# A change to a kernel

A Trainium2 kernel in raw Bass for eight cores. Each change is traced through the code before it is run; then its result is given, and at the end why.

## The inputs

The reference program's inputs, by name, type and shape, before any split over the cores:

~~~text
x: float32 [8, 256, 256]
ctx_2048: float32 [8, 1601, 256]
mask_BxS2_ff1: float32 [8, 1601]
L0_xattn_ln_w: float32 [256]
L0_xattn_ln_b: float32 [256]
L0_xattn_wq: float32 [2048, 256]
L0_xattn_wq_scale: float32 []
L0_xattn_q_in_scale: float32 [256]
L0_xattn_wqx: float32 [2048, 256]
L0_xattn_wqx_scale: float32 []
L0_xattn_qx_in_scale: float32 [256]
L0_xattn_wk: float32 [1024, 256]
L0_xattn_wk_scale: float32 []
L0_xattn_k_in_scale: float32 [256]
L0_xattn_wv: float32 [1024, 256]
L0_xattn_wv_scale: float32 []
L0_xattn_v_in_scale: float32 [256]
L0_xattn_w_kv_x: float32 [2048, 256]
L0_xattn_qln_w: float32 [128]
L0_xattn_qln_b: float32 [128]
L0_xattn_kln_w: float32 [128]
L0_xattn_kln_b: float32 [128]
L0_xattn_qxln_w: float32 [128]
L0_xattn_qxln_b: float32 [128]
L0_xattn_kxln_w: float32 [128]
L0_xattn_kxln_b: float32 [128]
L0_xattn_wproj: float32 [256, 4096]
L0_xattn_proj_w_scale: float32 []
L0_xattn_proj_in_scale: float32 []
L0_xattn_proj_smooth: float32 [4096]
L0_ffn_factors: float32 [8, 256, 256]
L0_ffn_bias: float32 [256]
L1_xattn_Wq: float32 [256, 256]
L1_xattn_bq: float32 [256]
L1_xattn_Wk: float32 [256, 256]
L1_xattn_bk: float32 [256]
L1_xattn_Wv: float32 [256, 256]
L1_xattn_bv: float32 [256]
L1_xattn_Wqf: float32 [64, 16]
L1_xattn_Wkf: float32 [64, 16]
L1_xattn_Wo: float32 [256, 256]
L1_xattn_bo: float32 [256]
L1_ffn_W_syn: float32 [1024, 256]
L1_ffn_b_syn: float32 [1024]
L1_ffn_W_out: float32 [256, 1024]
L1_ffn_b_out: float32 [256]
L1_ffn_gamma: float32 [256]
L1_ffn_beta: float32 [256]
~~~

## The kernel

This version passes the check below. Parts that the changes do not touch are left out, as marked.

~~~python
from contextlib import ExitStack
import concourse.bass as bass
from concourse import mybir
F32 = mybir.dt.float32
BF16 = mybir.dt.bfloat16
F16 = mybir.dt.float16
U16 = mybir.dt.uint16
U32 = mybir.dt.uint32
I32 = mybir.dt.int32
ALU = mybir.AluOpType
ACT = mybir.ActivationFunctionType
AX = mybir.AxisListType
CORES, P = 8, 128
S, H, T = 256, 256, 1601
NG, HPG, D = 8, 2, 128
ST, KC = S // P, H // P
# ... lines 17 to 20 left out
UNITS = 1 + HPG * ST
STEPS = NG * UNITS
TP = TT * P
WCOLS = (2 * HPG + 4) * D
WMAIN, WPROJ = KC * WCOLS, 2 * HPG * H
# ... lines 26 to 32 left out
LH, LD, LF = 16, 16, 64
VW = LD + 1
N = 1024
TOPK = int(N * (1.0 - 0.9))
TOPK_ROUNDS = -(-TOPK // 8)
VALUE_BITS = 31
SCALAR_BITS = 23
WARM, BUSY, LAST_ROUNDS = 6, [3, 3, 1, 1, 3], range(5, VALUE_BITS - SCALAR_BITS)
# ... lines 41 to 56 left out
def flat(ap):
    return ap.rearrange("p a b -> p (a b)")
def tile_rows(t):
    return P if t < TT - 1 else TAIL
class Seen:
    def __init__(self):
        self.n = {}
    def next(self, sem, by=1):
        self.n[id(sem)] = self.n.get(id(sem), 0) + by
        return self.n[id(sem)]
    def uses(self, sem):
        return self.next(sem) - 1
def build(nc, x, ctx_t, mask, wg, wp, cols, rows, ident_in, gamma, beta, factors, w_small, wf, wsyn, wout, bv_rows, out):
    es = ExitStack()
    with es:
# ... lines 72 to 75 left out
        def sem(name):
            return es.enter_context(nc.semaphore(name))
        ident, ones = sb("ident", [P, P]), sb("ones", [P, P])
# ... lines 79 to 87 left out
        b_syn_rows = sb("b_syn_rows", [P, N])
# ... lines 89 to 101 left out
        bd_sb = sb("bd_sb", [P, 2, 8 * LF])
# ... lines 103 to 115 left out
        proj_scale = sb("proj_scale", [P, NG])
        xres = sb("xres", [P, 3, ST, H])
        xn = sb("xn", [P, ST, H])
        xT_space = sb("xT_space", [P, KC * S])
        xT = xT_space[:].rearrange("p (k s) -> p k s", k=KC)
        bnst, mv = sb("bnst", [P, ST, 6]), sb("mv", [P, ST, 2])
        vare, rstd = sb("vare", [P, ST]), sb("rstd", [P, ST])
# ... lines 123 to 127 left out
        w16p = [sb(f"w16p{j}", [P, 2, WPROJ], F16) for j in range(2)]
# ... lines 129 to 146 left out
        fbf, fm = sb("fbf", [P, 2, S], BF16), sb("fm", [P, 2, S], BF16)
        fsum = xT_space[:, 0:S]
        kvT = xT_space[:, S:2 * S]
        catT = sb("catT", [P, 2, 2 * HPG, S], F16)
# ... lines 151 to 162 left out
        syn_sb = w16m[0][:].rearrange("p a n -> p (a n)").bitcast(F32).rearrange("p (k n) -> p k n", k=KC)
        wout_sb = w16m[1][:].rearrange("p a n -> p (a n)").bitcast(F32).rearrange("p (c h) -> p c h", h=H)
        small_sb = wraw[0][:, 0:2 * KC * H].rearrange("p (m k h) -> p m k h", m=2, k=KC)
        fac_sb = wraw[1][:, 0:KC * H].rearrange("p (k h) -> p k h", k=KC)
        wdump = b_syn_rows[:].bitcast(BF16)
        gammav = wraw[0][:, 2 * KC * H:2 * KC * H + H]
        betav = wraw[0][:, 2 * KC * H + H:2 * KC * H + 2 * H]
        ffn_bias_rows, bo_rows = [wraw[0][:, 2 * KC * H + n * H:2 * KC * H + (n + 1) * H] for n in (2, 3)]
        b_out_rows = bvv
        facs = nat[:, 0:8 * KC * H].rearrange("p (r n) -> p r n", r=8)
        tern = [[kx16[:, 0].rearrange("p a n -> p (a n)").bitcast(F32)[:, 0:N],
                 v32[:, 0].rearrange("p t d -> p (t d)")[:, 0:N]], [nat[:, n * N:n * N + N] for n in range(2)]]
        magnitudes = kx16[:, 0].rearrange("p a n -> p (a n)")[:, 0:2 * N].bitcast(BF16)
# ... lines 176 to 181 stand in the diff
        den = sb("den", [P, ST * LH])
        m8 = sb("m8", [P, 8])
        bound = sb("bound", [P, 1])
        bound_bits = bound[:].bitcast(U16)
        lead, lead_next = sb("lead", [P, 1]), sb("lead_next", [P, 1])
        keys = zw[:, 0, :].bitcast(I32)
        count, step = sb("count", [P, 2]), sb("step", [P, 2])
        compared = [early[:, 24 * S:24 * S + N // 2].bitcast(BF16), pT_self[:].rearrange("p h t s -> p (h t s)")[:, 0:N // 2].bitcast(BF16)]
        yout = xn
        pS = ps("pS", [P, 4, 512])
        pT = [ps(f"pT{i}", [P, 512]) for i in range(2)]
        pO = ps("pO", [P, 512])
        pM = ps("pM", [P, 512])
        pS_all = pS[:, :, :].rearrange("p a b -> p (a b)")
        early_in, small_in, late_in = sem("early_in"), sem("small_in"), sem("late_in")
        ctx_in = [sem(f"ctx_in{k}") for k in range(KC)]
        bd_in, mask_in, syn_in, fac_in, out_sent = sem("bd_in"), sem("mask_in"), sem("syn_in"), sem("fac_in"), sem("out_sent")
        raw_in = [sem(f"raw{j}_in") for j in range(2)]
        NEARLY, NLATE = 3, 7
        pool_ok = sem("pool_ok")
        s_full, sc_full, s_free = sem("s_full"), sem("sc_full"), sem("s_free")
        t_full, t_free = [sem(f"t{i}_full") for i in range(2)], [sem(f"t{i}_free") for i in range(2)]
        kv_full, lv_full, o_full, r_full, o_free = sem("kv_full"), sem("lv_full"), sem("o_full"), sem("r_full"), sem("o_free")
        f_full, f_free = sem("f_full"), sem("f_free")
        m_full, p_full, m_free, x_free = sem("m_full"), sem("p_full"), sem("m_free"), sem("x_free")
        xvar_ready, xrstd_ready, xn_ready = sem("xvar_ready"), sem("xrstd_ready"), sem("xn_ready")
        xT_ready, xs_ready, xq_ready = sem("xT_ready"), sem("xs_ready"), sem("xq_ready")
        lsquares_ready, lsquares_full, ltop_ready, lroot_ready = [sem(n) for n in ("lsquares_ready", "lsquares_full", "ltop_ready", "lroot_ready")]
        ctx_top_ready, ctx_top_full, tops_ready, tops_full = [sem(n) for n in ("ctx_top_ready", "ctx_top_full", "tops_ready", "tops_full")]
        ctx_scaled, ctx_hi, ctx_ready = sem("ctx_scaled"), sem("ctx_hi"), sem("ctx_ready")
        small_ready, lscale_ready, ln16_ready = sem("small_ready"), sem("lscale_ready"), sem("ln16_ready")
        lk_ready, lkf_ready, lkf_used, lv_ready = sem("lk_ready"), sem("lkf_ready"), sem("lkf_used"), sem("lv_ready")
        w_scaled, w_hi, w_made, w_used = sem("w_scaled"), sem("w_hi"), sem("w_made"), sem("w_used")
        squares_ready, squares_full, wtop_ready = sem("squares_ready"), sem("squares_full"), sem("wtop_ready")
        nat_in, var_ready, norm_ready = sem("nat_in"), sem("var_ready"), sem("norm_ready")
        staged, lo_made = sem("staged"), sem("lo_made")
        max_ready, exp_done, p_ready = sem("max_ready"), sem("exp_done"), sem("p_ready")
        fq_in, fq_ready, cat_ready = sem("fq_in"), sem("fq_ready"), sem("cat_ready")
        diag_ready = sem("diag_ready")
        abs_ready, abs_scaled, fac_ready = sem("abs_ready"), sem("abs_scaled"), sem("fac_ready")
# ... lines 222 to 227 stand in the diff
        def operand(j, n):
            if n < 13:
                lo, w = [(0, 512), (512, 512), (1024, 256)][n - 10]
                return [qk16[:, j, a, lo:lo + w] for a in range(2)], w
            lo, w = 512 * (n - 13), 512 if n < 16 else P
            return [kx16[:, j, a, lo:lo + w] for a in range(2)], w
        def chunks(u):
            return [(0, 4), (4, 8)] if u == 0 else [(lo, min(lo + 4, TT)) for lo in range(0, TT, 4)]
        def turned(u, c):
            if u == 0:
                return pT[c % 2][:], flat(pT_self[:, c])
# ... lines 239 to 284 left out
        def _(sp_):
            def load_package(p):
                if p >= 2:
                    sp_.wait_ge(w_made, p - 1)
# ... lines 289 to 292 left out
            for dst, src in [(xres[:, 0, :, :], x.rearrange("(s p) h -> p s h", p=P)), (colv[:], cols), (ident[:], ident_in)]:
                sp_.dma_start(dst, src).then_inc(early_in, 16)
# ... lines 295 to 297 left out
            for dst, src in [(bvv[:], bv_rows), (mask_sb[:], mask)]:
                sp_.dma_start(dst, src).then_inc(mask_in, 16)
            for p in range(1, PACKAGES):
                load_package(p)
            sp_.wait_ge(w_used, NG)
            sp_.dma_start(syn_sb, wsyn).then_inc(syn_in, 16)
            sp_.dma_start(wout_sb, wout).then_inc(syn_in, 16)
            for n, m in enumerate((0, 3)):
                sp_.dma_start(small_sb[:, n, :, :], w_small[:, m, :, :]).then_inc(late_in, 16)
            sp_.dma_start(gammav, gamma).then_inc(late_in, 16)
            sp_.dma_start(betav, beta).then_inc(late_in, 16)
            sp_.dma_start(wraw[0][:, 2 * KC * H + 2 * H:2 * KC * H + 4 * H], rows[:, 0:2 * H]).then_inc(late_in, 16)
            sp_.dma_start(b_out_rows[:], rows[:, 2 * H:3 * H]).then_inc(late_in, 16)
            sp_.dma_start(b_syn_rows[:], rows[:, 3 * H:3 * H + N]).then_inc(late_in, 16)
            sp_.wait_ge(lo_made, 7 * NG)
# ... lines 313 to 318 left out
        def _(pool):
            seen = Seen()
            def x_rsqrt(s0=0, s1=ST):
                pool.wait_ge(xvar_ready, seen.next(xvar_ready))
                pool.tensor_tensor(vare[:, s0:s1], mv[:, s0:s1, 1], eps_col[:, s0:s1], ALU.add)
                pool.drain()
                pool.tensor_tensor(rstd[:, s0:s1], vare[:, s0:s1], half_col[:, s0:s1], ALU.pow).then_inc(xrstd_ready, 1)
            def normalise(batch):
                rows_, stats, n = [(nat[:, 0:ST * 5 * D].rearrange("p (r d) -> p r d", d=D), mv_q, ST * 5),
                                   (kn[:, 0:BATCH_A], mv_k[:, 0:BATCH_A], BATCH_A),
                                   (kn[:, BATCH_A:TT], mv_k[:, BATCH_A:TT], TT - BATCH_A)][batch]
                pool.wait_ge(var_ready, seen.next(var_ready))
# ... lines 331 to 335 left out
                pool.tensor_tensor(rows_, rows_, rstd_n[:, 0:n].unsqueeze(2).to_broadcast([P, n, D]), ALU.mult).then_inc(norm_ready, 1)
            def low_part(j, n):
                pool.wait_ge(staged, seen.next(staged))
                k = seen.n[id(staged)] - 1
                o, w = operand(j, n)
                pool.tensor_tensor(o[1], stage[:, k % 2, 0:w], o[0], ALU.subtract).then_inc(lo_made, 1)
            def round_outputs():
                k = seen.next(fq_ready) - 1
                g, h = divmod(k, 4)
                pool.wait_ge(fq_ready, k + 1)
                pool.tensor_tensor(fsum, fbf[:, k % 2, :], fm[:, k % 2, :], ALU.add)
                pool.drain()
                pool.tensor_tensor(catT[:, g % 2, h, :], fsum, fm[:, k % 2, :], ALU.subtract).then_inc(cat_ready, 1)
                pool.drain()
            def bound_by_bits():
                pool.memset(lead[:], 0.5 - 2.0 ** -(SCALAR_BITS + 1))
                pool.drain().then_inc(bound_ready, 1)
                for n in range(SCALAR_BITS):
# ... lines 354 to 356 left out
                    pool.tensor_scalar(lead[:], count[:, 0:1], N - 2 * TOPK + 1.0, lead_next[:], ALU.is_le, ALU.add).then_inc(bound_ready, 1)
# ... lines 358 to 377 left out
            normalise(1)
            low_part(0, 11)
            normalise(2)
            low_part(0, 13)
            for U in range(STEPS + 2):
# ... lines 383 to 389 stand in the diff
                    normalise(0)
                for slot in range(4):
                    for n, g in items_at(U, slot):
                        if n >= 10:
                            low_part(g % 2, n)
                if r == 4:
                    for _ in outputs_done:
                        round_outputs()
                if r == 2 and more:
                    normalise(1)
                if r == 3 and more:
                    normalise(2)
            for _ in range(2):
                for s in range(ST):
                    x_rsqrt(s, s + 1)
# ... lines 405 to 415 stand in the diff
        def _(act):
            seen = Seen()
            def copy(o, i, scale=1.0):
                return act.activation(o, i, ACT.Copy, scale=scale)
            def item(n, G, slot=0):
                j = G % 2
                bank, free = item_bank(slot, n)
                act.wait_ge(m_full, seen.next(m_full))
                if n < 2:
                    copy(flat(qn[:, n, 0:2, :]), bank[:, 0:256], gsp[:, j, 0:1])
                    i = copy(flat(qn[:, n, 2:4, :]), bank[:, 256:512], gsp[:, j, 1:2])
                    i.then_inc(free, 1)
                elif n == 2:
                    kv_ = bank.rearrange("p (s c) -> p s c", s=ST)
                    copy(qn[:, :, 4, :], kv_[:, :, 0:D], gsp[:, j, 2:3])
                    copy(v32[:, G % VALUES, TT:TT + ST, :], kv_[:, :, D:2 * D]).then_inc(free, 1)
                elif n < 10:
# ... lines 433 to 436 left out
                    copy(v32[0:m, G % VALUES, t:t + k, :], kv_[:, :, D:2 * D]).then_inc(free, 1)
                else:
# ... lines 439 to 443 left out
                    act.activation(stage[:, k % 2, 0:w], bank[:, 0:w], ACT.Identity, bias=ln16[:, 4 + c:5 + c],
                                   scale=ln16[:, c:c + 1]).then_inc(free, 1)
# ... lines 446 to 450 left out
            def weight_squares(p, cols):
# ... lines 452 to 455 left out
                for c in cols:
                    if c < 2 and p < NG:
                        part = [main[:, :, 0:6 * D], main[:, :, 6 * D:8 * D]][c]
# ... lines 459 to 466 left out
            def exps(U):
# ... lines 468 to 476 left out
                i.then_inc(s_free, 1)
                act.drain().then_inc(exp_done, 1)
            def take_turned(U, which):
                u = U % UNITS
                for c in range(len(chunks(u))):
                    if c // 2 == which:
                        full = seen.next(t_full[c % 2])
                        if not turned_by_vector(c):
                            src, dst = turned(u, c)
                            act.wait_ge(t_full[c % 2], full)
                            copy(dst, src).then_inc(t_free[c % 2], 1)
            def outputs(U, late):
                for g, h in finished_at(U, late):
                    k = seen.next(o_full) - 1
                    act.wait_ge(o_full, k + 1)
                    if k >= 2:
                        act.wait_ge(fq_ready, k - 1)
                    if h < 2:
                        copy(fq[:, k % 2, :], pO[:, 0:S], cat_scale[:, g, h:h + 1]).then_inc(o_free, 1)
# ... lines 496 to 498 left out
            def ternary(w, which, stages):
                inverse = absum[:, 2 + which:3 + which]
                work = [(ACT.Identity, dict(scale=inverse, bias=round_cols[:, 0:1])), (ACT.Identity, dict(bias=round_cols[:, 1:2])),
                        (ACT.Sign, {})]
                for n in stages:
                    func, kw = work[n]
                    for half in range(2):
                        dst = tern[which][half]
                        act.activation(dst, dst if n else w[:, half * N:half * N + N], func, **kw)
                    act.drain()
                if stages[-1] == len(work) - 1:
                    act.sem_inc(tern_made, 1)
            def x_transposed():
                for s in range(ST):
                    act.wait_ge(t_full[s], seen.next(t_full[s]))
                    copy(xT[:, :, s * P:s * P + P], pT[s][:, 0:KC * P].rearrange("p (k s) -> p k s", k=KC)).then_inc(t_free[s], 1)
# ... lines 515 to 517 left out
            for h in range(8):
                act.dma_start(bd_sb[LD * h:LD * h + LD, :, LF * h:LF * h + LF], wf).then_inc(bd_in, 16)
# ... lines 520 to 525 left out
            act.wait_ge(t_full[0], seen.next(t_full[0]))
# ... lines 527 to 536 left out
            for c in range(4):
                act.wait_ge(s_full, seen.next(s_full))
# ... lines 539 to 542 left out
                i.then_inc(s_free, 1)
# ... lines 544 to 548 left out
            for t in range(TT + 2):
                if t < TT:
# ... lines 551 to 554 left out
                    act.activation(lkfb[t % 2][0:m, :].rearrange("p (o r n) -> p r o n", o=KC, r=4),
                                   pS[0:m, :, 0:S].rearrange("p r (o n) -> p r o n", o=KC), ACT.Relu).then_inc(f_free, 1)
# ... lines 557 to 572 left out
            for U in range(STEPS + 1):
                G, r = divmod(U, UNITS)
                turns = 0 < U <= STEPS
# ... lines 576 to 580 left out
                if U < STEPS and r not in EXPS_LATE:
                    exps(U)
                for n, g in items_at(U, 1):
                    item(n, g, 1)
                if U < STEPS and r in EXPS_LATE:
                    exps(U)
# ... lines 587 to 593 stand in the diff
                if 0 < U < STEPS:
                    take_turned(U - 1, 1)
                for n, g in items_at(U, 3):
                    item(n, g, 3)
                if r in (1, 2) and G + 3 < PACKAGES:
                    weight_squares(G + 3, [[0], [1, 2]][r - 1])
                if G == NG - 1 and r == 1:
                    act.wait_ge(syn_in, 16 * 2)
                    for n, w in enumerate((syn_sb, wout_sb)):
# ... lines 603 to 609 stand in the diff
            ternary(flat(wout_sb), 1, [2])
            x_transposed()
            for o in range(KC):
# ... lines 613 to 622 stand in the diff
            for n in range(SCALAR_BITS):
                act.wait_ge(bound_ready, n + 1)
                act.activation(compared[0], keys, ACT.Sign, bias=lead[:], scale=-(2.0 ** -(SCALAR_BITS - n)), accum_out=count[:, 0:1])
                act.drain().then_inc(counted, 1)
            for f in range(4):
                act.wait_ge(t_full[f % 2], seen.next(t_full[f % 2]))
                s = 1 - f // 2
                act.activation(hidT[:, 4 * (f % 2):4 * (f % 2) + 4, s * P:s * P + P],
                               pT[f % 2][:].rearrange("p (c s) -> p c s", c=4), ACT.Relu).then_inc(t_free[f % 2], 1)
                act.drain().then_inc(hidT_ready, 1)
        @block.tensor
        def _(pe):
            seen = Seen()
            turned_at = {}
            def reuse(free):
                before = seen.uses(free)
                if before:
                    pe.wait_ge(free, before)
            def product(o, pairs, first=True, last=True, lax=False):
                for n, (a, b) in enumerate(pairs):
                    i = pe.matmul(o, a, b, start=first and n == 0, stop=last and n == len(pairs) - 1, skip_group_check=lax)
                return i
# ... lines 645 to 652 left out
            def item(n, G, slot=0, in_use=False):
# ... lines 654 to 656 left out
                if n == 0:
                    pe.wait_ge(w_made, G + 1)
                if n in (10, 13, 15):
                    pe.wait_ge(norm_ready, 3 * G + {10: 1, 13: 2, 15: 3}[n])
                bank, free = item_bank(slot, n)
                if in_use:
                    pe.wait_ge(s_free, seen.n[id(s_free)])
# ... lines 664 to 734 left out
            def outputs(U, late):
                for g, h, part, after in outputs_at(U):
# ... lines 737 to 748 left out
                    else:
                        tiles = {HALF[0]: range(0, TT // 2), HALF[1]: range(TT // 2, TT)}.get(part, range(TT))
                        i = product(pO[:, s0 * P:s1 * P], [(v32[0:tile_rows(t), g % VALUES, t, :],
                                                            pT_cross[0:tile_rows(t), h - 2, t, s0 * P:s1 * P])
                                                           for t in tiles], first=part != HALF[1], last=part != HALF[0])
                        if part not in (HALF[0], TILE[0]):
                            pe.wait_ge(diag_ready, 2 * HPG * g + 2 * (h - 2) + ST)
                            for s in range(ST):
                                i = pe.matmul(pO[:, S + s * P:S + s * P + P], ones[:], diag[:, 2 * (h - 2) + s, :], start=True, stop=True,
                                              skip_group_check=True)
                    if part not in (HALF[0], TILE[0]):
                        i.then_inc(o_full, 1)
            def project(g):
                pe.wait_ge(cat_ready, 4 * (g + 1))
                pe.wait_ge(w_made, g + 3)
                reuse(m_free)
                wp_ = w16p[g % 2][:].rearrange("p a (c h) -> p a c h", h=H)
                for s in range(ST):
# ... lines 767 to 772 stand in the diff
                for _ in range(n):
                    pe.matmul(pS[:, 3, :] if bank is None else bank, ident[:], bd_sb[:, 1, :], start=True, stop=True)
            def turn_tiles(ready):
                for s in range(ST):
                    pe.wait_ge(ready, seen.next(ready))
                    reuse(t_free[s])
# ... lines 779 to 790 stand in the diff
            pe.matmul(pM[:, 0:2], ones[:], lsquares[:], start=True, stop=True).then_inc(lsquares_full, 1)
            pe.wait_ge(xn_ready, seen.next(xn_ready))
            turn_x(xn)
            pe.wait_ge(ctx_top_ready, 1)
            pe.matmul(pO[:, 0:1], ones[:], wmax[:, 0, 0:1], start=True, stop=True).then_inc(ctx_top_full, 1)
            pe.wait_ge(bd_in, 16 * 8)
            stay_busy(WARM)
            pe.wait_ge(small_ready, 1)
            for c in range(4):
                if seen.next(s_free) > 2:
                    pe.wait_ge(s_free, c - 1)
                n = min(512, T - 512 * c)
                pe.wait_ge(ctx_ready, min(c, 2) + 1)
                for o in range(KC):
                    i = product(pS[:, 2 * (c % 2) + o, 0:n], [ab for k in range(KC) for ab in three(
                        [small16[:, a, 0, k, o * P:o * P + P] for a in range(2)], [ctx16[:, a, k, 512 * c:512 * c + n] for a in range(2)])])
                i.then_inc(s_full, 1)
            pe.wait_ge(tops_ready, 1)
            pe.matmul(pM[:, 0:16], ones[:], wmax[:, 2:4, :].rearrange("p k c -> p (k c)"), start=True, stop=True).then_inc(tops_full, 1)
# ... lines 810 to 860 left out
            for U in range(STEPS + 1):
# ... lines 862 to 875 left out
                if U in (0, 2):
                    stay_busy(2, pT[1][:], t_free[1])
                for n, g in items_at(U, 2):
                    item(n, g, 2, in_use=r != 0 and U < STEPS)
                if 0 < U < STEPS:
                    turn(U - 1, 1)
                if r == 4 and 1 <= G < NG - 1:
                    project(G - 1)
                for n, g in items_at(U, 3):
                    item(n, g, 3)
                if U == 0:
                    turn_key_values()
                if G == NG - 1 and r == 2:
                    pe.wait_ge(abs_ready, 1)
# ... lines 890 to 899 stand in the diff
            stay_busy(BUSY[1])
            turn_tiles(xn_ready)
            reuse(s_free)
            seen.next(s_free)
            for s in range(ST):
                pe.wait_ge(xT_ready, seen.next(xT_ready))
                for o in range(KC):
                    i = product(pS[:, 2 + o, s * P:s * P + P], [(small_sb[:, 0, k, o * P:o * P + P], xT[:, k, s * P:s * P + P]) for k in range(KC)])
# ... lines 908 to 920 stand in the diff
            reuse(s_free)
            for s in range(ST):
# ... lines 923 to 930 stand in the diff
            turn_tiles(xn_ready)
            pe.wait_ge(syn_ready, 1)
            reuse(s_free)
# ... lines 934 to 941 stand in the diff
                    stay_busy(2 if n == 0 and k < TOPK_ROUNDS - 1 else 1)
                for f in range(2):
                    pe.wait_ge(hid_ready, 2 * n + f + 1)
                    reuse(t_free[f])
                    for c in range(4):
                        i = pe.transpose(pT[f][:, c * P:c * P + P], zw[:, s, (4 * f + c) * P:(4 * f + c + 1) * P], ident[:])
                    i.then_inc(t_full[f], 1)
                pe.wait_ge(wout_ready, 1)
                bank, free = [(pO, o_free), (pM, m_free)][n]
                reuse(free)
                y = bank[:, 0:H]
                for c in range(N // P):
                    if c % 4 == 0:
                        pe.wait_ge(hidT_ready, 2 * n + c // 4 + 1)
                    i = pe.matmul(y, hidT[:, c, s * P:s * P + P], wout_sb[:, c, :], start=(c == 0), stop=(c == N // P - 1))
                i.then_inc(y_full, 1)
        @block.vector
        def _(dve):
            seen = Seen()
            def ts(o, i, s1, op0, s2=None, op1=None):
                if op1 is None:
                    return dve.tensor_scalar(o, i, s1, None, op0)
                return dve.tensor_scalar(o, i, s1, s2, op0, op1)
            def statistics_x(src):
# ... lines 966 to 970 left out
                dve.drain().then_inc(xvar_ready, 1)
# ... lines 972 to 974 left out
            def apply_x(src, dst):
                dve.wait_ge(xrstd_ready, seen.next(xrstd_ready))
# ... lines 977 to 1019 left out
            def split_weights(p, piece=None, hi_by_scalar=False, last=True):
# ... lines 1021 to 1031 left out
                if last:
                    dve.drain().then_inc(w_made, 1)
            def statistics(batch):
                rows_, st, m_ = [([qn[:, s, h, :] for s in range(ST) for h in range(5)], bnst_q, mv_q),
                                 ([kn[:, t, :] for t in range(BATCH_A)], bnst_k[:, 0:BATCH_A], mv_k[:, 0:BATCH_A]),
                                 ([kn[:, t, :] for t in range(BATCH_A, TT)], bnst_k[:, BATCH_A:TT], mv_k[:, BATCH_A:TT])][batch]
                dve.wait_ge(nat_in, seen.next(nat_in))
# ... lines 1039 to 1054 left out
            def probabilities(U):
# ... lines 1056 to 1060 left out
                if u == 0:
                    for v in range(n):
                        part = xp[:, b, v * S:v * S + S]
                        i = ts(part, part, rinv[:, b, v:v + 1], ALU.mult)
                    i.then_inc(p_ready, 1)
                else:
                    if U > UNITS:
                        dve.wait_ge(o_full, 4 * (U // UNITS - 1) + (u - 1) // 2 + 3)
                    ts(diag[:, u - 1, :], ident[:], rinv[:, b, 0:1], ALU.mult).then_inc(diag_ready, 1)
            def take_turned(U, which):
                u = U % UNITS
                for c in range(len(chunks(u))):
                    if c // 2 == which:
                        full = seen.next(t_full[c % 2])
                        if turned_by_vector(c):
                            src, dst = turned(u, c)
                            dve.wait_ge(t_full[c % 2], full)
                            dve.tensor_copy(dst, src).then_inc(t_free[c % 2], 1)
            def exponents(dst, src):
                ts(dst.bitcast(U16), src.bitcast(U16), 0x7F80, ALU.bitwise_and)
                dve.drain()
                return ts(dst, dst, 2.0 ** -6, ALU.max, 1.5 * 2.0 ** 20, ALU.mult)
            def quantise(U, late):
                for g, h in finished_at(U, late):
                    k = seen.next(fq_in) - 1
                    dve.wait_ge(fq_in, k + 1)
                    if h >= 2:
                        dve.tensor_tensor(fq[:, k % 2, :], pO[:, S:2 * S], fraw[:, k % 2, :], ALU.mult).then_inc(o_free, 1)
                        dve.drain()
                    if k >= 2:
# ... lines 1091 to 1097 stand in the diff
                    i = dve.scalar_tensor_tensor(out=xres[:, 0, s, :], in0=pM[:, s * H:s * H + H], scalar=proj_scale[:, g:g + 1],
                                                 in1=xres[:, 0, s, :], op0=ALU.mult, op1=ALU.add)
                i.then_inc(m_free, 1)
            dve.wait_ge(early_in, 16 * NEARLY)
            dve.wait_ge(pool_ok, 1)
            layernorm(xres[:, 0, :, :], xn)
            statistics_x(xn)
# ... lines 1105 to 1108 left out
            ts(ltop[:], pM[:, 0:2], TINY, ALU.max).then_inc(ltop_ready, 1)
            apply_x(xn, xn)
            dve.sem_inc(xn_ready, 1)
# ... lines 1112 to 1128 left out
            def small_parts(c):
# ... lines 1130 to 1132 left out
                dve.scalar_tensor_tensor(out=lo, in0=stage[:, c, :], scalar=linv[:, 2 + c:3 + c], in1=hi,
                                         op0=ALU.mult, op1=ALU.subtract).then_inc(small_ready, 1)
# ... lines 1135 to 1152 left out
            def fp8_tokens(c):
# ... lines 1154 to 1160 left out
                dve.tensor_tensor(flat(xq[:, c, :, :]), fsum0, fm0[:, c, :], ALU.subtract).then_inc(xq_ready, 1)
# ... lines 1162 to 1192 left out
            def linear_values(t):
                m = tile_rows(t)
                dve.wait_ge(lv_full, t + 1)
                dve.scalar_tensor_tensor(out=lv[0:m, t, :, 0:LD], in0=pO[0:m, 0:H].rearrange("p (h c) -> p h c", h=LH),
                                         scalar=lscale[0:m, 1:2], in1=bvv[0:m, :].rearrange("p (h c) -> p h c", h=LH),
                                         op0=ALU.mult, op1=ALU.add).then_inc(o_free, 1)
# ... lines 1199 to 1230 left out
            def key_value_blocks():
# ... lines 1232 to 1235 left out
                i.then_inc(o_free, 1)
                dve.drain().then_inc(kvbd_ready, 1)
            def sum_factors():
                dve.wait_ge(fac_in, 16)
                facf = flat(fac_sb)
                dve.tensor_tensor(facf, facs[:, 0, :], facs[:, 1, :], ALU.add)
                for n in range(2, 8):
                    dve.drain()
                    dve.tensor_tensor(facf, facf, facs[:, n, :], ALU.add)
                dve.drain()
                ts(facf, facf, 8.0 ** -0.5, ALU.mult)
                dve.drain().then_inc(fac_ready, 1)
            def ternary_less(w, which):
                dve.wait_ge(tern_made, which + 1)
                for half in range(2):
                    part = w[:, half * N:half * N + N]
# ... lines 1252 to 1262 stand in the diff
                turns = 0 < U <= STEPS
                if U < STEPS:
                    maxima(U)
                if r == 0 and G < NG:
                    weight_root(G + 2, pS[:, 2, 0:3])
# ... lines 1268 to 1271 left out
                if U == STEPS:
                    sum_factors()
                quantise(U, 0)
                if r == 0 and G < NG:
                    package_scales(G + 2)
                if r in PIECES and G < NG:
                    split_weights(G + 2, PIECES[r], last=r == 4)
# ... lines 1279 to 1291 left out
                if G == NG - 1 and r == 2:
                    dve.wait_ge(p_full, seen.next(p_full))
                    ts(absum[:, 0:2], pM[:, 0:2], 1.0 / (N * H), ALU.mult).then_inc(m_free, 1)
                    dve.drain()
                    ts(absum[:, 2:4], absum[:, 0:2], 1e-8, ALU.add)
# ... lines 1297 to 1299 left out
            def normed(src, s):
                dve.bn_stats(bnst[:, s, :], src[:, s, :])
                dve.drain()
                dve.bn_aggr(mv[:, s, :], bnst[:, s, :])
                dve.drain().then_inc(xvar_ready, 1)
            def apply_norm(src):
                for s in range(ST):
                    dve.wait_ge(xrstd_ready, seen.next(xrstd_ready))
                    ts(xn[:, s, :], src[:, s, :], mv[:, s, 0:1], ALU.subtract, rstd[:, s:s + 1], ALU.mult)
                    dve.drain().then_inc(xn_ready, 1)
            def add_rows(dst, src, rows_):
# ... lines 1311 to 1338 stand in the diff
                num = pS[:, s, 0:LH * VW].rearrange("p (h c) -> p h c", h=LH)
                ts(den_[:, s, :], num[:, :, LD], 1e-8, ALU.add)
                dve.drain()
                dve.reciprocal(den_[:, s, :], den_[:, s, :])
                dve.drain()
                i = dve.tensor_tensor(xn[:, s, :].rearrange("p (h c) -> p h c", h=LH), num[:, :, 0:LD],
                                      den_[:, s, :].unsqueeze(2).to_broadcast([P, LH, LD]), ALU.mult)
# ... lines 1346 to 1367 stand in the diff
                dve.max(m8[:], left)
                dve.drain().then_inc(round_done, 1)
                if r < TOPK_ROUNDS - 1:
# ... lines 1371 to 1376 stand in the diff
            dve.drain()
            for bit in reversed(range(VALUE_BITS - SCALAR_BITS)):
                dve.tensor_scalar(compared[1], z[:, 0, :], bound[:], None, ALU.is_ge, ALU.add, accum_out=count[:, 1:2])
                dve.drain()
                ts(step[:, 1:2], count[:, 1:2], TOPK - 0.5, ALU.is_lt, -float(1 << bit), ALU.mult)
                dve.drain().then_inc(round_done, 1)
                dve.scalar_tensor_tensor(out=bound_bits[:, 0:1], in0=bound_bits[:, 0:1], scalar=float((1 << bit) >> 1), in1=step[:, 1:2],
                                         op0=ALU.add, op1=ALU.add)
                dve.drain()
            hidden(0, bound[:])
            for n, s in enumerate((1, 0)):
                y = xres[:, 0, s, :]
                dve.wait_ge(y_full, n + 1)
                dve.tensor_tensor(y, (pO if n == 0 else pM)[:, 0:H], xres[:, 1, s, :], ALU.add)
                dve.drain()
                dve.bn_stats(bnst[:, s, :], y)
                dve.drain()
                dve.bn_aggr(mv[:, s, :], bnst[:, s, :])
                dve.drain().then_inc(xvar_ready, 1)
                ts(y, y, mv[:, s, 0:1], ALU.subtract)
                dve.drain()
                dve.wait_ge(xrstd_ready, seen.next(xrstd_ready))
                dve.scalar_tensor_tensor(out=y, in0=y, scalar=rstd[:, s:s + 1], in1=gammav, op0=ALU.mult, op1=ALU.mult)
                dve.drain()
                dve.tensor_tensor(yout[:, s, :], y, xres[:, 2, s, :], ALU.add).then_inc(out_ready, 1)
# ... lines 1402 to 1446 left out
~~~

## The check

Each version is built for the chip and then run in the instruction-level simulator with its race detector on. The run must end, and the outputs must be finite and agree with the reference within bounds. A version can fail by a data race, a semaphore race, a deadlock, NaN or inf, wrong values, a read of memory that it has not written, or a refusal by the build. The simulator fills memory that was never written with NaN and refuses most reads of bytes that still belong to an earlier tile.

## Change 1, to the kernel above

~~~diff
--- before.py
+++ after.py
@@ -176,6 +176,7 @@
         lqT = stage[:, :, 0:S]
         big = early
         lqf = big[:, 0:8 * S].rearrange("p (a s) -> p a s", a=8)
+        lqf4 = big[:, 0:8 * S].rearrange("p (o r s) -> p o r s", o=KC, r=4)
         hidT = big[:, 8 * S:16 * S].rearrange("p (a s) -> p a s", a=8)
         z = big[:, 16 * S:16 * S + ST * N].rearrange("p (s n) -> p s n", s=ST)
         zw = xp[:, :, 0:N]
@@ -222,6 +223,7 @@
         tern_made, syn_ready, wout_ready = sem("tern_made"), sem("syn_ready"), sem("wout_ready")
         lq_ready, lqf_ready, kvbd_ready, att_ready = sem("lq_ready"), sem("lqf_ready"), sem("kvbd_ready"), sem("att_ready")
         kvT_ready, kvT_full = sem("kvT_ready"), sem("kvT_full")
+        xres_ready, cat_last, lqf_full = sem("xres_ready"), sem("cat_last"), sem("lqf_full")
         z_full, hid_ready, hidT_ready, out_ready = sem("z_full"), sem("hid_ready"), sem("hidT_ready"), sem("out_ready")
         keys_ready, counted, bound_ready, round_done = sem("keys_ready"), sem("counted"), sem("bound_ready"), sem("round_done")
         y_full = sem("y_full")
@@ -383,7 +385,7 @@
                 G, r = divmod(U, UNITS)
                 more = G + 1 < NG
                 outputs_done = finished_at(U - 1, 0) + finished_at(U - 1, 1) if U else []
-                if r != 4:
+                if r != 4 and U <= STEPS:
                     for _ in outputs_done:
                         round_outputs()
                 if r == 1 and more:
@@ -405,11 +407,6 @@
             for s in range(ST):
                 x_rsqrt(s, s + 1)
             bound_by_bits()
-            pool.wait_ge(xn_ready, 1 + 3 * ST)
-            pool.wait_ge(late_in, 16 * NLATE)
-            for s in range(ST):
-                pool.tensor_tensor(xres[:, 2, s, :], xres[:, 2, s, :], betav, ALU.add)
-            pool.drain()
             x_rsqrt(1, 2)
             x_rsqrt(0, 1)
         @block.scalar
@@ -587,7 +584,7 @@
                 if U == STEPS:
                     take_turned(U - 1, 1)
                     act.wait_ge(abs_scaled, 1)
-                    ternary(flat(syn_sb), 0, range(2))
+                    ternary(flat(syn_sb), 0, [0])
                 outputs(U, 1)
                 for n, g in items_at(U, 2):
                     item(n, g, 2)
@@ -603,7 +600,7 @@
                         act.activation(magnitudes, flat(w), ACT.Abs, accum_out=absum[:, 4 + n:5 + n])
                         act.drain()
                     act.sem_inc(abs_ready, 1)
-            ternary(flat(syn_sb), 0, [2])
+            ternary(flat(syn_sb), 0, [1, 2])
             act.wait_ge(fac_ready, 1)
             ternary(flat(wout_sb), 1, range(2))
             x_transposed()
@@ -613,10 +610,9 @@
                 act.wait_ge(s_full, seen.next(s_full))
                 act.activation(lqT[:, o, :], pS[:, 2 + o, 0:S], ACT.Identity, bias=col["bq"][:, o:o + 1]).then_inc(s_free, 1)
                 act.drain().then_inc(lq_ready, 1)
-            for o in range(KC):
-                act.wait_ge(s_full, seen.next(s_full))
-                act.activation(flat(lqf[:, 4 * o:4 * o + 4, :]), flat(pS[:, 2 * o:2 * o + 2, :]), ACT.Relu).then_inc(s_free, 1)
-                act.drain().then_inc(lqf_ready, 1)
+            act.wait_ge(lqf_full, 1)
+            act.activation(lqf4[:, :, 0:2], pS[:, 0:2, :].rearrange("p r (o s) -> p o r s", o=KC), ACT.Relu).then_inc(s_free, 1)
+            act.drain().then_inc(lqf_ready, 1)
             x_transposed()
             x_transposed()
             act.wait_ge(keys_ready, 1)
@@ -767,6 +763,20 @@
                     i = product(pM[:, s * H:s * H + H], [(catT[:, g % 2, c, s * P:s * P + P], wp_[:, a, c, :])
                                                          for c in range(2 * HPG) for a in range(2)])
                 i.then_inc(p_full, 1)
+            def project_last(g):
+                wp_ = w16p[g % 2][:].rearrange("p a (c h) -> p a c h", h=H)
+                last = 2 * HPG - 1
+                def heads(s, part):
+                    return product(pS[:, s, 0:H], [(catT[:, g % 2, c, s * P:s * P + P], wp_[:, a, c, :]) for c in part for a in range(2)],
+                                   first=part[0] == 0, last=part[-1] == last, lax=True)
+                reuse(s_free)
+                pe.wait_ge(cat_ready, 4 * g + last)
+                pe.wait_ge(w_made, g + 3)
+                for s in range(ST):
+                    heads(s, range(last))
+                pe.wait_ge(cat_last, 1)
+                for s in range(ST):
+                    heads(s, [last]).then_inc(p_full, 1)
             def stay_busy(n, bank=None, free=s_free):
                 if id(free) in seen.n:
                     pe.wait_ge(free, seen.n[id(free)])
@@ -779,12 +789,17 @@
                     for k in range(KC):
                         i = pe.transpose(pT[s][:, k * P:k * P + P], xn[:, s, k * P:k * P + P], ident[:])
                     i.then_inc(t_full[s], 1)
+            def carry(src, more=()):
+                for s in range(ST):
+                    pe.wait_ge(xres_ready, seen.next(xres_ready))
+                    bank, free = [(pO, o_free), (pM, m_free)][s]
+                    reuse(free)
+                    product(bank[:, 0:H], [(ident[:], a) for a in (xres[:, src, s, :], *more)], last=False, lax=True)
             def by_tokens(weights):
                 for s in range(ST):
                     pe.wait_ge(xT_ready, seen.next(xT_ready))
-                    bank, free = [(pO, o_free), (pM, m_free)][s]
-                    reuse(free)
-                    product(bank[:, 0:H], [(xT[:, k, s * P:s * P + P], weights[:, k, :]) for k in range(KC)]).then_inc(r_full, 1)
+                    product([pO, pM][s][:, 0:H], [(xT[:, k, s * P:s * P + P], weights[:, k, :]) for k in range(KC)],
+                            first=False, lax=True).then_inc(r_full, 1)
             pe.wait_ge(early_in, 16 * NEARLY)
             pe.wait_ge(pool_ok, 1)
             pe.wait_ge(lsquares_ready, 1)
@@ -890,10 +905,9 @@
                     reuse(m_free)
                     pe.matmul(pM[:, 0:2], ones[:], absum[:, 4:6], start=True, stop=True).then_inc(p_full, 1)
             project(NG - 2)
-            stay_busy(1)
-            project(NG - 1)
-            stay_busy(BUSY[0])
+            project_last(NG - 1)
             pe.wait_ge(late_in, 16 * NLATE)
+            carry(0, [ffn_bias_rows])
             turn_tiles(xn_ready)
             pe.wait_ge(fac_ready, 1)
             by_tokens(fac_sb)
@@ -908,13 +922,13 @@
                     if s == ST - 1:
                         i.then_inc(s_full, 1)
             for p in range(LH // 2):
-                if p % 4 == 0:
-                    pe.wait_ge(lq_ready, p // 4 + 1)
-                    seen.next(s_free)
-                i = pe.matmul(pS[:, p // 2, (p % 2) * S:(p % 2) * S + S], bd_sb[:, 0, (p % 4) * P:(p % 4) * P + P], lqT[:, p // 4, :],
-                              start=True, stop=True)
-                if p % 4 == 3:
-                    i.then_inc(s_full, 1)
+                o, r = divmod(p, 4)
+                if p == 0:
+                    pe.wait_ge(lq_ready, KC)
+                    seen.next(s_free, 2)
+                i = pe.matmul(pS[:, r, o * S:o * S + S], bd_sb[32 * r:32 * r + 32, 0, r * P:r * P + P], lqT[32 * r:32 * r + 32, o, :],
+                              start=True, stop=True, skip_group_check=True)
+            i.then_inc(lqf_full, 1)
             stay_busy(BUSY[2], pM[:], m_free)
             pe.wait_ge(kvbd_ready, 1)
             pe.wait_ge(lqf_ready, 2)
@@ -923,8 +937,7 @@
                 for p in range(LH // 2):
                     i = pe.matmul(pS[:, s, p * 2 * VW:(p + 1) * 2 * VW], lqf[:, p, s * P:s * P + P], kvbd[:, p, :], start=True, stop=True)
                 i.then_inc(sc_full, 1)
-            for _ in range(BUSY[3]):
-                pe.matmul(pS[:, 3, :], ident[:], bd_sb[:, 1, :], start=True, stop=True)
+            carry(1)
             turn_tiles(att_ready)
             by_tokens(small_sb[:, 1])
             stay_busy(BUSY[4])
@@ -934,8 +947,7 @@
             for s in range(ST):
                 pe.wait_ge(xT_ready, seen.next(xT_ready))
                 for c in range(2):
-                    i = product(pS[:, 2 * s + c, :], [(xT[:, k, s * P:s * P + P], syn_sb[:, k, 512 * c:512 * c + 512]) for k in range(KC)])
-                i.then_inc(z_full, 1)
+                    product(pS[:, 2 * s + c, :], [(xT[:, k, s * P:s * P + P], syn_sb[:, k, 512 * c:512 * c + 512]) for k in range(KC)]).then_inc(z_full, 1)
             for n, s in enumerate((1, 0)):
                 for k in range(TOPK_ROUNDS) if n == 0 else LAST_ROUNDS:
                     pe.wait_ge(round_done, n * TOPK_ROUNDS + k + 1)
@@ -1091,7 +1103,14 @@
                         dve.wait_ge(cat_ready, k - 1)
                     ts(fbf[:, k % 2, :], fq[:, k % 2, :], FP8_MAX, ALU.min, -FP8_MAX, ALU.max)
                     dve.drain()
-                    exponents(fm[:, k % 2, :], fbf[:, k % 2, :]).then_inc(fq_ready, 1)
+                    i = exponents(fm[:, k % 2, :], fbf[:, k % 2, :])
+                    if U < STEPS or not late:
+                        i.then_inc(fq_ready, 1)
+                    else:
+                        dve.drain()
+                        dve.tensor_tensor(kvT, fbf[:, k % 2, :], fm[:, k % 2, :], ALU.add)
+                        dve.drain()
+                        dve.tensor_tensor(catT[:, g % 2, h, :], kvT, fm[:, k % 2, :], ALU.subtract).then_inc(cat_last, 1)
             def accumulate(g):
                 dve.wait_ge(p_full, seen.next(p_full))
                 for s in range(ST):
@@ -1252,11 +1271,12 @@
                     dve.scalar_tensor_tensor(out=tern[which][half], in0=tern[which][half], scalar=absum[:, which:which + 1], in1=part,
                                              op0=ALU.mult, op1=ALU.subtract)
                 dve.drain()
-            def straight_through(w, which, done):
-                for half in range(2):
+            def straight_through(w, which, halves, done=None):
+                for half in halves:
                     part = w[:, half * N:half * N + N]
-                    dve.tensor_tensor(part, part, tern[which][half], ALU.add)
-                dve.drain().then_inc(done, 1)
+                    i = dve.tensor_tensor(part, part, tern[which][half], ALU.add)
+                if done is not None:
+                    dve.drain().then_inc(done, 1)
             for U in range(STEPS + 1):
                 G, r = divmod(U, UNITS)
                 more = G + 1 < NG
@@ -1311,28 +1331,39 @@
                 for s in range(ST):
                     dve.tensor_tensor(dst[:, s, :], src[:, s, :], rows_[:], ALU.add)
                 dve.drain()
-            def residual(dst, src):
-                for s in range(ST):
-                    bank, free = [(pO, o_free), (pM, m_free)][s]
+            def residual(dst, rows_):
+                banks = [(pO[:, 0:H], o_free), (pM[:, 0:H], m_free)]
+                for s, (bank, free) in enumerate(banks):
                     dve.wait_ge(r_full, seen.next(r_full))
-                    dve.tensor_tensor(xres[:, dst, s, :], bank[:, 0:H], xres[:, src, s, :], ALU.add).then_inc(free, 1)
+                    dve.bn_stats(bnst[:, s, :], bank)
                     dve.drain()
-                    normed(xres[:, dst], s)
-                apply_norm(xres[:, dst])
+                    dve.bn_aggr(mv[:, s, :], bnst[:, s, :])
+                    dve.drain().then_inc(xvar_ready, 1)
+                for s, (bank, free) in enumerate(banks):
+                    dve.wait_ge(xrstd_ready, seen.next(xrstd_ready))
+                    ts(xn[:, s, :], bank, mv[:, s, 0:1], ALU.subtract, rstd[:, s:s + 1], ALU.mult)
+                    dve.drain().then_inc(xn_ready, 1)
+                for s, (bank, free) in enumerate(banks):
+                    dve.tensor_tensor(xres[:, dst, s, :], bank, rows_, ALU.add).then_inc(free, 1)
+                dve.drain().then_inc(xres_ready, ST)
             accumulate(NG - 2)
-            ternary_less(flat(syn_sb), 0)
-            accumulate(NG - 1)
             dve.drain()
             for s in range(ST):
+                dve.wait_ge(p_full, seen.next(p_full))
+                i = dve.scalar_tensor_tensor(out=xres[:, 0, s, :], in0=pS[:, s, 0:H], scalar=proj_scale[:, NG - 1:NG],
+                                             in1=xres[:, 0, s, :], op0=ALU.mult, op1=ALU.add)
+                if s == ST - 1:
+                    i.then_inc(s_free, 1)
+                dve.drain().then_inc(xres_ready, 1)
                 normed(xres[:, 0], s)
             apply_norm(xres[:, 0])
             dve.wait_ge(late_in, 16 * NLATE)
-            add_rows(xres[:, 0, :, :], xres[:, 0, :, :], ffn_bias_rows)
-            residual(1, 0)
-            add_rows(xres[:, 1, :, :], xres[:, 1, :, :], bo_rows)
-            straight_through(flat(syn_sb), 0, syn_ready)
-            ternary_less(flat(wout_sb), 1)
-            straight_through(flat(wout_sb), 1, wout_ready)
+            residual(1, bo_rows)
+            ternary_less(flat(syn_sb), 0)
+            dve.wait_ge(lqf_full, 1)
+            ts(lqf4[:, :, 2:4], pS[:, 2:4, :].rearrange("p r (o s) -> p o r s", o=KC), 0.0, ALU.max).then_inc(s_free, 1)
+            dve.drain().then_inc(lqf_ready, 1)
+            straight_through(flat(syn_sb), 0, range(2), syn_ready)
             den_ = den[:].rearrange("p (s h) -> p s h", s=ST)
             for s in range(ST):
                 dve.wait_ge(sc_full, STEPS + 1 + s)
@@ -1346,22 +1377,27 @@
                 if s == ST - 1:
                     i.then_inc(s_free, 1)
                 dve.drain().then_inc(att_ready, 1)
-            residual(2, 1)
+            residual(2, betav)
             add_rows(xres[:, 1, :, :], xn, b_out_rows)
-            def biased(s):
-                dve.wait_ge(z_full, s + 1)
-                i = dve.tensor_tensor(z[:, s, :], flat(pS[:, 2 * s:2 * s + 2, :]), b_syn_rows[:], ALU.add)
-                if s == ST - 1:
-                    i.then_inc(s_free, 1)
-                dve.drain()
+            ternary_less(flat(wout_sb), 1)
+            def biased(s, key=False):
+                for c in range(2):
+                    dve.wait_ge(z_full, 2 * s + c + 1)
+                    half = slice(512 * c, 512 * c + 512)
+                    i = dve.tensor_tensor(z[:, s, half], pS[:, 2 * s + c, :], b_syn_rows[:, half], ALU.add)
+                    if s == ST - 1 and c == 1:
+                        i.then_inc(s_free, 1)
+                    dve.drain()
+                    if key:
+                        ts(keys[:, half], z[:, 0, half].bitcast(I32), VALUE_BITS - SCALAR_BITS, ALU.arith_shift_right)
             def hidden(s, least):
                 for f in range(2):
                     lo, hi = f * N // 2, (f + 1) * N // 2
                     dve.scalar_tensor_tensor(out=zw[:, s, lo:hi], in0=z[:, s, lo:hi], scalar=least, in1=z[:, s, lo:hi],
                                              op0=ALU.is_ge, op1=ALU.mult).then_inc(hid_ready, 1)
-            biased(0)
-            ts(keys, z[:, 0, :].bitcast(I32), VALUE_BITS - SCALAR_BITS, ALU.arith_shift_right)
+            biased(0, key=True)
             dve.drain().then_inc(keys_ready, 1)
+            straight_through(flat(wout_sb), 1, [0])
             biased(1)
             for r in range(TOPK_ROUNDS):
                 left = z[:, 1, :] if r == 0 else zw[:, 1, :]
@@ -1371,6 +1407,7 @@
                     dve.match_replace(zw[:, 1, :], m8[:], left, -3.0e38)
                     dve.drain()
             hidden(1, m8[:, (TOPK - 1) % 8:(TOPK - 1) % 8 + 1])
+            straight_through(flat(wout_sb), 1, [1], wout_ready)
             dve.wait_ge(bound_ready, SCALAR_BITS + 1)
             LOW = VALUE_BITS - SCALAR_BITS
             ts(bound[:].bitcast(U32), lead[:], 2.0 ** LOW, ALU.mult, 2.0 ** (LOW - 1), ALU.add)
~~~

### Trace

1. The hunks in order.
- `lqf4`: a second view of `lqf`, split (o, r, s).
- Three new semaphores: `xres_ready`, `cat_last`, `lqf_full`.
- Pool: no rounding at U = STEPS+1; the `betav` add is dropped with its `xn_ready` and `late_in` waits.
- ACT: ternary stage 1 of `syn_sb` moves later; the `lqf` Relu becomes one instruction over pS banks 0 and 1.
- PE: `project_last` in pS banks 0 and 1; `carry` opens groups in pO and pM; `by_tokens` closes them; `lqf` products use 32 rows each; `z_full` counts per bank.
- PE filler matmuls of `BUSY[0]` and `BUSY[3]` are dropped.
- DVE: rounds the last head through `kvT`, reads the last projection from pS, normalises straight from PSUM, takes Relu of banks 2 and 3, and moves the ternary work.

2. Last head. U=STEPS=20 gives r=0. Unit 19, the second token tile of head 3, is turned there. DVE's late branch writes `kvT`, drains, writes `catT[:, 1, 3, :]` and increments `cat_last`. Is exactly one output finished there? Pool skips everything from `finished_at(STEPS, ...)`, while PE waits `cat_ready` for 4*3+3 = 15. That holds if the late list is head 3 alone and the early list is empty. `finished_at` is left out. Head 2 uses units 1 and 2, turned at r=2 and r=3, so nothing printed places its end at U=20. With that placement Pool makes 15 increments. The printed lines show no shortage.

3. Memory of that rounding. `fsum` is columns 0:S and `kvT` is S:2S, so Pool's scratch is disjoint. Drains separate `exponents`, the add and the subtract. For k=15, `cat_ready` is awaited at 14, so slot 1 of `fbf`/`fm` is free. ACT next writes `xT` after `t_full`, which follows PE's `xn_ready` wait and hence this DVE work. `catT` slot 1 was last read by `project(1)`, at G=2 r=4, well before. It closes.

4. `project_last(3)`. `reuse(s_free)` waits for every earlier release and counts one. Bank 0 opens with `part[0] == 0`, three heads, then bank 1. After `cat_last`, `heads(s, [3])` has first=False, and no other start touches these banks. Each s increments `p_full`; DVE takes two `seen.next(p_full)` after `accumulate(NG - 2)`. DVE releases `s_free` once, at s=1. The removed `project`/`accumulate` pair took one `m_free` claim and one release together. DVE reads bank 0 only after its own increment while PE may write bank 1: different banks.

5. `carry(0)`. It waits `xres_ready` 1 and 2, given after a drain in the last-projection loop. `late_in` precedes the read of `ffn_bias_rows`. Starting at ident·`xres`, the group stays open until `by_tokens` adds with first=False. Could something clear pO or pM between? Only `turn_tiles` runs, on pT; `stay_busy(BUSY[1])` comes later on pS bank 3. For `carry(1)`, the fillers `stay_busy(BUSY[2], pM[:], m_free)` precede it, and `turn_tiles(att_ready)` alone is between. By the Trainium skill's PSUM page, start clears bits of its own bank only. Accumulation stands.

6. Algebra of `residual`. First: bank = xres0 + ffn bias + product; the norm is on bank; xres1 = bank + `bo_rows`. Formerly the norm also came before `bo_rows`. Second: bank = xres1 + product, normed; xres2 = bank + `betav`, formerly done by Pool. `add_rows(xres1, xn, b_out_rows)` is unchanged, and PE's read of xres1 is finished by `r_full`. Values agree.

7. Counts there. `xres_ready` is 1, 2, then +2 = 4, then 6; PE waits 1, 2, 3, 4. The wait for 3 is met only by the jump to 4. One engine increments it. `xvar_ready`/`xrstd_ready` still alternate per s with Pool's two rounds of ST plus one of ST. `mv` column 1 is written while Pool reads column 0. Each `tensor_tensor` has one PSUM input. Bank releases come after the last read. `carry` claims o_free and m_free in place of `by_tokens`, so the claims still match.

8. The `lqf` products. r=0..3 takes rows 32r..32r+31; `bd_sb` there holds blocks h=2r and 2r+1 at columns 128r..128r+127, which is `r * P`. The dropped rows are zeros of the block diagonal. Do row tiles collide? The skill's PSUM page forbids different row tiles in one bank at once. Row tile r always writes bank r: p=0 and p=4 both use tile 0, bank 0, columns 0:256 and 256:512. The second start clears bits, not the finished data. The last full-height products in banks 2 and 3 are done, since `lq_ready` reaches KC=2. Banks 0 and 1 were released through `s_free` before the lq products. Start partition 96 is a legal row position per the TensorE page.

9. Readers of these banks. ACT reads banks 0 and 1 and DVE reads 2 and 3, both after `lqf_full`, raised by the last matmul; matmuls complete in order. Bank r, column o·S goes to `lqf4[:, o, r]` = `lqf[4o+r]` = pair p. Each side gives one `s_free` and one `lqf_ready`. PE counts `seen.next(s_free, 2)` and waits for both totals, so the order of the two increments does not matter. `s_full` loses two increments and two waits together.

10. Deadlock around DVE's new order. DVE: residual 1, `ternary_less(syn)` on `tern_made` 1, `lqf_full`, `syn_ready`, then `sc_full`. ACT gives `tern_made` 1 and 2 before its first `x_transposed`. PE reaches `lqf_full` with `xn_ready`, `xT_ready` and `lq_ready` only, none behind DVE's `lqf_full` wait. `kvbd_ready` was raised by an earlier call whose place is left out but is not moved. No cycle.

11. Ternary memory. `tern[0]` gets stage 0 at U=STEPS as before; later stages stay on ACT with drains. `tern[1]` lies in `nat`, written after `fac_ready`. Splitting `straight_through(wout)` leaves half 0 after keys and half 1 after `hidden(1, ...)`; the final drain raises `wout_ready` once, and PE waits for it after its transposes. `syn_ready` follows both halves.

12. `biased`. `z_full` rises 1..4, one per bank; DVE waits 2s+c+1. It reads bank 0 while PE may fill bank 1. `keys` halves are written after the drain of `z`, and one drain precedes `keys_ready`. `s_free` is released at s=1, c=1; the next filler in bank 3 waits for it.

13. Pool's removed waits guarded only the `betav` add; DVE waits `late_in` before its own use, and gives `xres[:, 2]` a drain before the final read. Pool's `x_rsqrt` has its own waits.

14. No fault appears. The riskiest piece is the 15 plus 1 split of roundings, which rests on the unprinted `finished_at`; `pe.wait_ge(cat_ready, 4 * g + last)` together with `cat_last` closes it if head 3 alone ends at U=20. Next is the open group of `carry`, closed by `first=False` and no start between. The forecast is a pass.

Verdict before the run: it passes the check (chance of passing: 83 in 100).

### Result

The version passed the check. It also gave the right result on a Trainium2 chip.

## Why change 1 passed

A near version failed with a data race:

~~~text
PsumBankConflict: PSUM bank conflict (core 0): DVE READ(pS) and the earlier PE WRITE(pS) both use PSUM bank 0, partitions 0-31, and nothing orders them: the earlier instruction is PE instruction #2907 and engine DVE is only synchronized with PE instructions through #2905.
Prior Instruction I-5765 :  PE Matmult out=[dt.float32@pS_set+256:[[2048, 128], [1, 256]]] in=[dt.float16@w16p1_set+1792:[[2048, 128], [1, 256]], dt.float16@catT_set+1920:[[2048, 128], [1, 128]]] start_tensor_calc=False stop_tensor_calc=True tile_size=(128, 128) tile_position=(0, 0)  update:S[p_full]++1
[cut]
~~~

From that version to this one (the hunks that bear on the fault; 5 others are left out):

~~~diff
--- before.py
+++ after.py
@@ -768,5 +768,5 @@
                 last = 2 * HPG - 1
                 def heads(s, part):
-                    return product(pS[:, 0, s * H:s * H + H], [(catT[:, g % 2, c, s * P:s * P + P], wp_[:, a, c, :]) for c in part for a in range(2)],
+                    return product(pS[:, s, 0:H], [(catT[:, g % 2, c, s * P:s * P + P], wp_[:, a, c, :]) for c in part for a in range(2)],
                                    first=part[0] == 0, last=part[-1] == last, lax=True)
                 reuse(s_free)
@@ -1349,7 +1348,8 @@
                 dve.drain().then_inc(xres_ready, ST)
             accumulate(NG - 2)
+            dve.drain()
             for s in range(ST):
                 dve.wait_ge(p_full, seen.next(p_full))
-                i = dve.scalar_tensor_tensor(out=xres[:, 0, s, :], in0=pS[:, 0, s * H:s * H + H], scalar=proj_scale[:, NG - 1:NG],
+                i = dve.scalar_tensor_tensor(out=xres[:, 0, s, :], in0=pS[:, s, 0:H], scalar=proj_scale[:, NG - 1:NG],
                                              in1=xres[:, 0, s, :], op0=ALU.mult, op1=ALU.add)
                 if s == ST - 1:
~~~

`heads` puts the two token tiles of the last projection in `pS[:, s, 0:H]`. `pS` is `[P, 4, 512]` in F32, so index s selects a 2 KiB bank. After `cat_last`, PE finishes tile 0, increments `p_full` and goes straight on to tile 1. DVE starts reading tile 0 at the first count. Nothing orders that read against tile 1's matmuls, and with separate banks nothing needs to.

The near version wrote and read `pS[:, 0, s * H:s * H + H]`, so both tiles lay in bank 0. Its message names PE #2907, writing `pS_set+256` with `update:S[p_full]++1`. That is the last matmul of tile 1. DVE is synchronized only through #2905, likely tile 0's last matmul, two instructions earlier. Disjoint columns do not help: the message reports the conflict by bank and partitions, and the Trainium skill's PSUM page says a different address in the same bank and quadrant still collides.

The other new sharing also holds. After `lqf_full`, ACT reads banks 0 and 1 and DVE reads banks 2 and 3, and each row tile r writes only bank r. The open groups from `carry` stay intact because `by_tokens` uses `first=False` and no start touches pO or pM in between.

The trace in hindsight. The forecast was right. Step 4 decided it with "different banks".

False:
- Step 2, "U=STEPS=20", "4*3+3 = 15", "Unit 19": NG is 8 and UNITS 5, so STEPS is 40, the wait is 4*7+3 = 31, and the unit is 39.
- Step 3, "k=15", "awaited at 14", "`project(1)`, at G=2": k=31, 30, and `project(5)` at G=6.
- Step 4, "`project_last(3)`": the argument is 7.
- Step 10, "gives `tern_made` 1 and 2 before its first `x_transposed`": `ternary(flat(wout_sb), 1, [2])` follows that call. "`xn_ready`, `xT_ready` and `lq_ready` only": PE also waits there for `xres_ready`, `fac_ready`, `late_in`, `s_free`, `t_free`, `o_free` and `m_free`, none of them given behind DVE's `lqf_full` wait.
- Step 14, "15 plus 1": 31 plus 1.

The structure survives these corrections. Steps 2 and 14 rested on the unprinted `finished_at`, and step 8's zeros and step 10's `kvbd_ready` on left-out lines. The pass settles them for this version.

To carry over. When a PSUM result is split into parts that are signalled one by one, check that a part being read shares no bank and quadrant with a part the PE may still be writing; disjoint columns are not enough.
